# A change to a kernel

A Trainium2 kernel in raw Bass. Each change is traced through the code before it is run; then its result is given, and at the end why.

## The inputs

From the reference program:

~~~python
kernel_name = 'mk_adaln_attn_ffn_d4_seqx_r8_a2a9c1'
~~~

The reference program's inputs, by name, type and shape:

~~~text
x: float32 [4, 256, 256]
fside_BxSxS_0: float32 [4, 256, 256]
cond_512: float32 [4, 64]
L0_cond_w: float32 [256]
L0_cond_u: float32 [256]
L0_attn_w_qkv: float32 [256, 768]
L0_attn_b_qkv: float32 [768]
L0_attn_w_out: float32 [256, 256]
L0_attn_b_out: float32 [256]
L0_cond2_w: float32 [256]
L0_cond2_u: float32 [256]
L0_ffn_gate_w: float32 [16, 256]
L0_ffn_w13: float32 [16, 352, 256]
L0_ffn_w2: float32 [16, 256, 176]
L0_ffn_sw13: float32 [704, 256]
L0_ffn_sw2: float32 [256, 352]
L1_cond_w: float32 [256]
L1_cond_u: float32 [256]
L1_attn_key: float32 [2, 256, 256]
L1_attn_value: float32 [2, 256, 256]
L1_attn_Wqkv: float32 [768, 256]
L1_attn_Wproj: float32 [256, 256]
L1_attn_bproj: float32 [256]
L1_cond2_w: float32 [256]
L1_cond2_u: float32 [256]
L1_ffn_router_w: float32 [8, 256]
L1_ffn_gate_w: float32 [8, 176, 256]
L1_ffn_up_w: float32 [8, 176, 256]
L1_ffn_down_w: float32 [8, 256, 176]
L2_cond_w: float32 [256]
L2_cond_u: float32 [256]
L2_attn_A: float32 [256, 64]
L2_attn_B: float32 [256, 64]
L2_attn_C_w: float32 [256, 256]
L2_attn_C_b: float32 [256]
L2_attn_D_w: float32 [256, 256]
L2_attn_D_b: float32 [256]
L2_attn_log_delta: float32 [256]
L2_cond2_w: float32 [256]
L2_cond2_u: float32 [256]
L2_ffn_w_gate: float32 [1024, 256]
L2_ffn_w_up: float32 [1024, 256]
L2_ffn_w_down: float32 [256, 1024]
L2_ffn_ln_weight: float32 [1024]
L3_cond_w: float32 [256]
L3_cond_u: float32 [256]
L3_attn_Wq: float32 [256, 512]
L3_attn_Wk: float32 [256, 256]
L3_attn_Wv: float32 [256, 256]
L3_attn_Wo: float32 [512, 256]
L3_cond2_w: float32 [256]
L3_cond2_u: float32 [256]
L3_ffn_Wg: float32 [8, 256, 256]
L3_ffn_Wu: float32 [8, 256, 256]
L3_ffn_Wd: float32 [8, 256, 256]
L3_ffn_Ga: float32 [2, 256, 64]
L3_ffn_Gb: float32 [2, 64, 256]
L3_ffn_Ua: float32 [2, 256, 64]
L3_ffn_Ub: float32 [2, 64, 256]
L3_ffn_Da: float32 [2, 256, 64]
L3_ffn_Db: float32 [2, 64, 256]
L3_ffn_Wr: float32 [256, 8]
L3_ffn_temperature: float32 [1]
~~~

## The kernel

This version passes the check below. Parts that the changes do not touch are left out, as marked.

~~~python
from contextlib import ExitStack
import numpy as np
import concourse.bass as bass
from concourse import mybir
F32 = mybir.dt.float32
F32R = mybir.dt.float32r
BF16 = mybir.dt.bfloat16
ALU = mybir.AluOpType
ACT = mybir.ActivationFunctionType
AX = mybir.AxisListType
P = 128
B, T, C = 4, 256, 256
N = B * T
KC = C // P
HALF = N // 2
HEADS, SLOT = 16, 32
GROUPS = HEADS * SLOT // P
CONDS = 8
EXPERT_ROWS = 16
GRANULES = P // EXPERT_ROWS
E30 = float(np.exp(np.float32(30.0)))
MAGIC = float(1.5 * 2 ** 23)
NEG = -1.0e30
CAP = 50.0
L2I = 1024
TILES = N // P
ATTN_COLS = 2 * GROUPS * P + C
G_SLOT = (0, 3, 1, 0, 2, 3, 1, 2)
UNITS = ([(0, 0)] + [u for b in range(B) for u in ((0, b + 1), (1, b)) if u != (0, B)]
# ... lines 30 to 36 stand in the diff
    with ctx:
        def sb(name, shape, dt=F32):
            return ctx.enter_context(nc.sbuf_tensor(name, shape, dt))
        def sem(name):
            return ctx.enter_context(nc.semaphore(name))
        banks = ctx.enter_context(nc.psum_tensor("bank", [P, 8, 512], F32))
        bank = [banks[:, i, :] for i in range(8)]
        x = sb("x", [P, KC, N])
        work = sb("work", [P, 4, N])
        h = work[:, 0:2, :]
        h_hi = sb("h_hi", [P, KC, N], F32R)
        h_lo = sb("h_lo", [P, KC, N], F32R)
        G = sb("G", [P, 4, KC, N])
        side = sb("side", [P, KC, N])
        ek = sb("ek", [P, KC, N])
        ekv = sb("ekv", [P, KC, N])
        wu = sb("wu", [P, 2, KC, CONDS])
        cond_bc = work[:, 3, 0:B * 64].rearrange("p (b d) -> p b d", b=B)
        tf4 = sb("tf4", [P, 4, B])
        ew = sb("ew", [P, 2, KC * CONDS])
        decay = sb("decay", [P, KC, CONDS * B])
        keep = sb("keep", [P, KC, CONDS * B])
        gscale = sb("gscale", [P, 2, B])
        wkv_y = sb("wkv_y", [P, 2, KC, T])
        wkv_e = sb("wkv_e", [P, KC, T])
        wkv_num = sb("wkv_num", [P, KC, T])
        ident = sb("ident", [P, P])
# ... lines 64 to 69 stand in the diff
        turn_bias = sb("turn_bias", [P, 2, GROUPS])
        w_attn = sb("w_attn", [P, KC, ATTN_COLS])
        w_out = sb("w_out", [P, 4, C])
        bias_attn = sb("bias_attn", [P, 8 + KC + KC])
        bias_v = sb("bias_v", [P, C])
        hb = sb("hb", [P, KC, T])
        sum_rows = sb("sum_rows", [P, GROUPS, P])
        sum_pick = sb("sum_pick", [P, GROUPS, P])
        slot_one = sb("slot_one", [P, 1])
        v_sb = sb("v_sb", [P, 2, HEADS * SLOT])
        prob_mem = sb("probs", [P, 8 * 512])
        probs = prob_mem[:, 0:4 * 512].rearrange("p (d k) -> p d k", d=4)
        probs_t = prob_mem[:, 4 * 512:6 * 512].rearrange("p (d k) -> p d k", d=2)
        attn_t = prob_mem[:, 6 * 512:8 * 512].rearrange("p (g t) -> p g t", t=T)
        w_raw = sb("w_raw", [P, 2, 768])
        w_gu_hi = sb("w_gu_hi", [P, 2, 512], F32R)
        w_gu_lo = sb("w_gu_lo", [P, 2, 512], F32R)
        w_d_hi = sb("w_d_hi", [P, 2, 256], F32R)
        w_d_lo = sb("w_d_lo", [P, 2, 256], F32R)
        c_rows = sb("c_rows", [P, 2, N])
        act_s = sb("act_s", [P, 2, 512])
# ... lines 91 to 93 left out
        act_lo = sb("act_lo", [P, 2, 512], F32R)
# ... lines 95 to 109 left out
        qk = c_rows[:, :, :].rearrange("p a (b t) -> p (a b) t", t=T)
        rope_a = act_s[:, 0, :].rearrange("p (g t) -> p g t", g=2)
        rope_b = act_s[:, 1, :].rearrange("p (g t) -> p g t", g=2)
        c_t = prob_mem[0:16, 2 * N:3 * N]
# ... lines 114 to 119 left out
        c_dram = {l: nc.dram_tensor(f"c_{l}", (e, N), F32).ap() for l, e in (("L0", 16), ("L1", 8), ("L3", 8))}
# ... lines 121 to 138 left out
        const_p = sem("const_p")
# ... lines 140 to 152 left out
        def den_dve(dve, o, e=None):
            n, b = UNITS[o]
            tok = slice(b * T, b * T + T)
            e = wkv_e[:, :, :] if e is None else e[:, :, tok]
            dve.wait_ge(wkv_exp, o + 1)
            dve.wait_ge(wkv_bwd, 4 * o + 4)
            dve.scalar_tensor_tensor(out=wkv_num[:, :, :], in0=e, scalar=E30, in1=side[:, :, tok],
# ... lines 160 to 260 left out
            for f in range(2):
                sp.dma_start(w_raw[:, f, :], io["L3_w"][2 * e + f]).then_inc(lora_raw[f], 16)
        def lora_out_sp(sp, e):
            sp.wait_ge(lora_add, 10 * e + 10)
            for f in range(2):
                sp.dma_start(lora_dram[2 * e + f], w_raw[:, f, :]).then_inc(lora_out, 16)
            sp.wait_ge(lora_out, 32 * e + 32)
        def setup_pool(pool):
            pool.memset(ident[:, :], 0.0).then_inc(const_p, 1)
            pool.memset(ident_bf[:, :], 0.0).then_inc(const_p, 1)
            pool.memset(negmask[:, :], 0.0).then_inc(const_p, 1)
            pool.memset(sum_cols[:, :, :], 0.0).then_inc(const_p, 1)
            pool.memset(starts[:, :], 1.0).then_inc(const_p, 1)
            pool.memset(half_c[:, :], -0.5).then_inc(const_p, 1)
            pool.memset(magic_c[:, 0:1], MAGIC).then_inc(const_p, 1)
            pool.memset(magic_c[:, 1:2], -MAGIC).then_inc(const_p, 1)
            pool.memset(floor_c[:, 0:1], -1e-8).then_inc(const_p, 1)
# ... lines 278 to 284 stand in the diff
                pool.affine_select(out=m[:, :], in_=m[:, :], compare_op=ALU.not_equal, fill=1.0, base=0,
                                   pattern=[[-1, P]], channel_multiplier=1).then_inc(const_p, 1)
            sum_pool(pool, 0)
            A0.turn_weights_pool(pool)
            for b in range(1, B):
                tok = slice(b * T, b * T + T)
                pool.wait_ge(setup_a, 5)
                pool.tensor_tensor(ekv[:, :, tok], ek[:, :, tok], side[:, :, tok], ALU.mult).then_inc(setup_p, 1)
            for at in (0, 2 * P):
                m = negmask[:, at:at + P]
                pool.affine_select(out=m, in_=m, compare_op=ALU.is_ge, fill=NEG, base=0,
                                   pattern=[[-1, P]], channel_multiplier=1).then_inc(const_p, 1)
            for g in range(GROUPS):
                pool.memset(sum_cols[:, g, g::GROUPS], 1.0).then_inc(const_p, 1)
                split = sum_rows[:, g, :].rearrange("p (j d) -> p j d", d=SLOT)
                pool.affine_select(out=split, in_=split, compare_op=ALU.not_equal, fill=1.0, base=-g,
                                   pattern=[[-SLOT, P // SLOT], [0, SLOT]], channel_multiplier=1).then_inc(const_p, 1)
                split = sum_pick[:, g, g::GROUPS].rearrange("p (j i) -> p j i", j=P // SLOT)
                pool.affine_select(out=split, in_=split, compare_op=ALU.not_equal, fill=1.0, base=-16,
                                   pattern=[[-SLOT, P // SLOT], [0, SLOT // GROUPS]], channel_multiplier=1).then_inc(const_p, 1)
        def ternary_abs_act(act, i, half):
            if half == 0:
                act.wait_ge(wq_in, 16 * i + 16)
            act.activation(wq_flat[i][:, half * N:half * N + N], wq_raw[:, half * N:half * N + N], ACT.Abs,
# ... lines 309 to 317 left out
        def ternary_round_dve(dve, i, half):
            if half == 0:
                dve.wait_ge(wq_step, 7 * i + 3)
            w = wq_raw[:, half * N:half * N + N]
            dve.tensor_scalar(w, w, wq_stat[:, i, 2:3], MAGIC, ALU.mult, ALU.add).then_inc(wq_step, 1)
        def ternary_clip_dve(dve, i, half):
            dve.wait_ge(wq_step, 7 * i + 4 + half)
            w = wq_raw[:, half * N:half * N + N]
            dve.tensor_scalar(w, w, MAGIC + 1.0, MAGIC - 1.0, ALU.min, ALU.max).then_inc(wq_step, 1)
        def ternary_act(act, i, half):
            act.wait_ge(wq_step, 7 * i + 6 + half)
            a = act.activation(wq_flat[i][:, half * N:half * N + N], wq_raw[:, half * N:half * N + N], ACT.Identity,
# ... lines 330 to 332 left out
        def setup_act(act):
# ... lines 334 to 343 left out
            act.activation(ek[:, :, T:N], ek[:, :, T:N], ACT.Exp).then_inc(setup_a, 1)
# ... lines 345 to 348 left out
            for half in range(2):
                tok = slice(half * HALF, half * HALF + HALF)
                act.activation(work[:, 2:4, tok], x[:, :, tok], ACT.Tanh, scale=0.5).then_inc(n_tanh, 1)
            act.preload_act_table_set("natural_log_exp_and_others")
            act.wait_ge(const_p, 10)
            inv_act(act, 0)
        def setup_dve(dve):
# ... lines 356 to 359 left out
            dve.tensor_scalar(ek[:, :, T:N], side[:, :, T:N], 30.0, None, ALU.min).then_inc(setup_v, 1)
# ... lines 361 to 408 left out
        attn_w = {l: sem(f"{l}_attn_w") for l in ("L0", "L1", "L3")}
# ... lines 410 to 433 left out
        class SoftmaxAttention:
# ... lines 435 to 437 left out
            def __init__(self, name, gate, units, x_ready, x_value, first, causal):
# ... lines 439 to 447 left out
                self.tanh = work[:, 2:4, :] if causal else prob_mem[:, 0:2 * N].rearrange("p (k t) -> p k t", k=KC)
            def mixed(self, b):
                return attn_t if self.causal else work[:, b, :].rearrange("p (g t) -> p g t", t=T)
            def proj_pe(self, pe, b, n):
# ... lines 452 to 458 left out
                if n == 2 and b == 0 and not self.causal:
                    pe.wait_ge(F0.x_done, 4)
# ... lines 461 to 463 left out
                for g in range(2):
                    for kc in range(KC):
                        mm = pe.matmul(to[:, g * T:g * T + T], w_attn[:, kc, (pair * 2 + g) * P:(pair * 2 + g + 1) * P],
                                       self.inputs(b)[:, kc, :], start=(kc == 0), stop=(kc == KC - 1))
                mm.then_inc(n_proj, 1)
            def values_pe(self, pe, b):
                pe.wait_ge(n_added, 4 * (self.first + b) + 1)
                for tt in range(2):
                    for kc in range(KC):
                        mm = pe.matmul(bank[7][:, tt * C:tt * C + C], self.inputs(b)[:, kc, tt * P:tt * P + P],
                                       w_attn[:, kc, 2 * GROUPS * P:ATTN_COLS], start=(kc == 0), stop=(kc == KC - 1))
                mm.then_inc(n_vproj, 1)
            def heads(self, p):
                return ((i, (2 * p + i) // 4, slice(SLOT * ((2 * p + i) % 4), SLOT * ((2 * p + i) % 4) + SLOT)) for i in range(2))
# ... lines 478 to 510 left out
            def scores_t_pe(self, pe, b, g):
# ... lines 512 to 515 left out
                for k, q0, at in self.keys:
                    for j in range(4):
                        rows = slice(SLOT * j, SLOT * j + SLOT)
# ... lines 519 to 562 left out
            def pe(self, pe):
                pe.wait_ge(attn_w[self.name], 32)
                if self.name == "L0":
                    pe.wait_ge(const_p, CONSTS)
# ... lines 567 to 618 left out
            def tanh_act(self, act):
                if not self.causal:
                    for half in range(2):
                        act.wait_ge(self.x_ready, self.x_value + 2 * half)
                        tok = slice(half * HALF, half * HALF + HALF)
                        act.activation(self.tanh[:, :, tok], x[:, :, tok], ACT.Tanh, scale=0.5).then_inc(n_tanh, 1)
# ... lines 625 to 627 left out
            def heads_act(self, act, b, n):
# ... lines 629 to 637 left out
                if pair < 2:
                    a = act.activation(dst, src.rearrange("p (g t) -> p g t", g=2), ACT.Copy, scale=0.25)
# ... lines 640 to 648 left out
            def ctx_act(self, act, b, half):
# ... lines 650 to 653 left out
                act.activation(self.mixed(b)[:, 2 * half:2 * half + 2, :], bank[6].rearrange("p (g t) -> p g t", g=2), ACT.Copy)\
# ... lines 655 to 742 left out
            def turn_weights_pool(self, pool):
                pool.wait_ge(attn_w["L0"], 32)
                w = [w_attn[:, kc, 0:2 * GROUPS * P].rearrange("p (h s) -> p h s", s=SLOT) for kc in range(KC)]
                for kc in range(KC):
                    q, k = w[kc][:, 0:HEADS, :], w[kc][:, HEADS:2 * HEADS, :]
# ... lines 748 to 809 left out
            def dve(self, dve):
                if self.name == "L0":
                    dve.wait_ge(misc_in, 16 * 7)
                    dve.wait_ge(const_p, CONSTS)
# ... lines 814 to 908 left out
        c_copied = sem("c_copied")
# ... lines 910 to 922 left out
        class CappedAttention:
# ... lines 924 to 933 left out
            def values_pe(self, pe, b):
                pe.wait_ge(c_gated, b + 1)
                if b == 1:
                    pe.wait_ge(c_copied, 3)
                if b >= 2:
                    pe.wait_ge(c_normed, 2 * b - 3)
                for tt in range(2):
                    for kc in range(KC):
                        mm = pe.matmul(bank[4][:, tt * C:tt * C + C], hb[:, kc, tt * P:tt * P + P],
                                       w_attn[:, kc, 2 * GROUPS * P:ATTN_COLS], start=(kc == 0), stop=(kc == KC - 1))
                mm.then_inc(c_vproj, 1)
            def heads_pe(self, pe, b, n):
                to = bank[4] if n == 2 else bank[5]
                if n == 0 and b == 1:
                    pe.wait_ge(c_copied, 4)
                if n == 0 and b >= 2:
                    pe.wait_ge(c_normed, 2 * b - 2)
                if n in (1, 3):
                    pe.wait_ge(c_copied, 4 * b + (1 if n == 1 else 2))
# ... lines 953 to 957 left out
                for g in range(2):
                    for kc in range(KC):
                        mm = pe.matmul(to[:, g * T:g * T + T], w_attn[:, kc, (pair * 2 + g) * P:(pair * 2 + g + 1) * P],
                                       hb[:, kc, :], start=(kc == 0), stop=(kc == KC - 1))
                mm.then_inc(c_proj, 1)
            def scores_pe(self, pe, b, g):
# ... lines 964 to 968 left out
                for k, q0, at in self.KEYS:
                    for j in range(4):
                        rows = slice(SLOT * j, SLOT * j + SLOT)
# ... lines 972 to 974 left out
            def mix_pe(self, pe, b, g):
# ... lines 976 to 984 left out
                for k, q0, at in self.KEYS:
                    for j in range(4):
                        rows, v0 = slice(SLOT * j, SLOT * j + SLOT), b % 2 * C + (4 * g + j) // 2 * SLOT
                        pe.matmul(bank[6][rows, q0:T], v_sb[:, k, v0:v0 + SLOT], p[:, j, at:at + T - q0],
                                  start=(k == 0), stop=(k == 1), tile_position=(0, SLOT * j))
                for k, q0, at in self.KEYS:
                    for j in range(4):
                        rows = slice(SLOT * j, SLOT * j + SLOT)
# ... lines 993 to 995 left out
            def spread_pe(self, pe, b):
                pe.wait_ge(c_inv, b + 1)
                for half in range(2):
                    if b < B - 1:
                        pe.wait_ge(c_copied, 4 * (b + 1) + 3 + half)
                    elif half == 0:
# ... lines 1002 to 1015 left out
            def pe(self, pe):
                pe.wait_ge(attn_w["L3"], 32)
# ... lines 1018 to 1051 left out
            def heads_act(self, act, b, n):
# ... lines 1053 to 1056 left out
                act.activation(self.qk[b % 2][:, 2 * pair:2 * pair + 2, :], src.rearrange("p (g t) -> p g t", g=2), ACT.Copy)\
                   .then_inc(c_copied, 1)
# ... lines 1059 to 1067 left out
            def ctx_act(self, act, b, g):
# ... lines 1069 to 1071 left out
                act.activation(self.mixed[b % 2][:, g, :], bank[6][:, 0:T], ACT.Copy).then_inc(c_ctx, 1)
            def act(self, act):
# ... lines 1074 to 1100 left out
                F3.tanh_act(act, 0)
# ... lines 1102 to 1114 left out
            def rope_dve(self, dve, b, n):
# ... lines 1116 to 1121 left out
                dve.wait_ge(c_copied, 4 * b + n + 1)
# ... lines 1123 to 1140 left out
            def dve(self, dve):
# ... lines 1142 to 1170 left out
                F3.gate_h_dve(dve, 0)
                self.norm_dve(dve, B - 1)
                F3.low_h_dve(dve, 0)
# ... lines 1174 to 1192 left out
            sem("ffn_c_turned"),
            sem("ffn_c_copied"),
            sem("ffn_c_out"),
            sem("ffn_x_done"),
        ]
        chunk_sems = [
            sem("ffn_gu_hi"),
            sem("ffn_gu_lo"),
            sem("ffn_d_hi"),
            sem("ffn_d_lo"),
            sem("ffn_gate_mm"),
            sem("ffn_up_mm"),
            sem("ffn_down"),
            sem("ffn_silu"),
            sem("ffn_act_hi"),
            sem("ffn_mul"),
# ... lines 1209 to 1214 stand in the diff
                self.before = before
                self.name, self.gate, self.order, self.plain, self.E, self.rows = name, gate, order, plain, experts, rows
                self.chunks = len(order)
                self.units, self.unit_from, self.x_ready, self.x_value, self.route_at = units, unit_from, x_ready, x_value, route_at
                self.sources = sources
                s = lambda n: sem(f"{name}_ffn_{n}")
                self.tanh, self.gated, self.hi, self.lo, self.logits, self.c_turned, self.c_copied, self.c_out, self.x_done = ffn_sems
                self.r_step, self.r_act = s("r_step"), s("r_act")
                self.w_in, self.c_in = [s("w_in0"), s("w_in1")], [s("c_in0"), s("c_in1")]
# ... lines 1224 to 1229 stand in the diff
                self.logit_bank = bank[7 if name == "L3" else 4]
                self.early = name != "L1"
                first = c_rows[:, 0, :].rearrange("p (k t) -> p k t", k=KC) if name == "L3" else h[:, :, 0:HALF]
                self.h = (first, h[:, :, HALF:N])
            def count(self, p, half):
                return 2 * (self.c0 + p) + half + 1
            def weights(self, p, half):
                return 2 * (self.w0 + p - self.plain) + half + 1
            def pieces(self, p):
                r0 = self.order[p] * P
# ... lines 1240 to 1246 stand in the diff
                    sp.wait_ge(self.gu_lo, self.c0 + p - 1)
                sp.dma_start(w_raw[:, p % 2, :], self.sources(self.order[p])).then_inc(self.w_in[p % 2], 16)
            def load_c(self, sp, p):
                if p >= self.plain + 2:
                    sp.wait_ge(self.weighted, self.weights(p - 2, 1))
                for r0, r1, e in self.pieces(p):
                    sp.dma_start(c_rows[r0:r1, p % 2, :], c_dram[self.name][e].unsqueeze(0).to_broadcast([r1 - r0, N]))\
                      .then_inc(self.c_in[p % 2], 16)
            def prefetch_sp(self, sp):
                if self.before is not None:
                    sp.wait_ge(self.d_lo, self.c0)
                    sp.wait_ge(self.gu_lo, self.c0)
                for p in (0, 1):
                    self.load_w(sp, p)
            def sp(self, sp):
                self.load_w(sp, 2)
                self.load_w(sp, 3)
# ... lines 1264 to 1271 stand in the diff
                    if 4 <= p < self.chunks:
                        self.load_w(sp, p)
                    if self.name == "L0":
                        for i in range(3):
                            if p == TERNARY[i] + 3:
                                wq_sum_sp(sp, i)
                            if p == TERNARY[i] + 4:
                                wq_back_sp(sp, i)
                            if p == TERNARY[i] + 8 and i < 2:
                                wq_load_sp(sp, i + 1)
            def three(self, pe, o, w_hi, w_lo, r_hi, r_lo, start, stop):
# ... lines 1283 to 1305 stand in the diff
                    pe.wait_ge(L.d_lo, L.c0 + p + 1)
                if p == 0 and half == 0:
                    pe.wait_ge(L.r_step, 1 if L.name != "L3" else 2)
                    if not L.plain:
                        pe.wait_ge(L.c_copied, 2 * L.k + 2)
                pe.wait_ge(L.act_lo, L.count(p, half))
                for m in range(KC):
                    w = slice(m * P, m * P + P)
                    mm = L.three(pe, bank[4 + 2 * m + half][:, :], w_d_hi[:, slot, w], w_d_lo[:, slot, w],
                                 act_hi[:, half, :], act_lo[:, half, :], p == 0, p == L.chunks - 1)
                mm.then_inc(L.down, 1)
            def logits_pe(self, pe, half):
                L, E = self, self.E
                pe.wait_ge(L.gated, 2 * L.k + half + 1)
                for i in range(4):
                    tt = 4 * half + i
                    for kc in range(KC):
                        mm = pe.matmul(L.logit_bank[:, tt * E:tt * E + E], L.h[half][:, kc, i * P:i * P + P],
                                       w_route[:, L.route_at, kc, 0:E], start=(kc == 0), stop=(kc == KC - 1))
                if half:
                    mm.then_inc(L.logits, 1)
            def turn_pe(self, pe):
                L, E = self, self.E
                if L.plain:
                    pe.wait_ge(L.act_lo, L.count(1, 0))
                pe.wait_ge(L.r_step, L.route_steps)
                for half in range(2):
                    for tt in range(4):
# ... lines 1334 to 1339 stand in the diff
                if L.early:
                    L.gate_up_pe(pe, 0, 0)
                    L.logits_pe(pe, 1)
                else:
                    L.logits_pe(pe, 1)
                    L.gate_up_pe(pe, 0, 0)
                L.gate_up_pe(pe, 0, 1)
                if L.plain:
                    L.gate_up_pe(pe, 1, 0)
                    L.down_pe(pe, 0, 0)
                    L.gate_up_pe(pe, 1, 1)
                    L.down_pe(pe, 0, 1)
                    L.turn_pe(pe)
                    L.down_pe(pe, 1, 0)
                    pe.wait_ge(L.c_copied, 2 * L.k + 2)
                    L.gate_up_pe(pe, 2, 0)
                    L.gate_up_pe(pe, 2, 1)
                    L.down_pe(pe, 1, 1)
                else:
                    if L.name == "L1":
                        L.turn_pe(pe)
                    L.gate_up_pe(pe, 1, 0)
# ... lines 1362 to 1372 stand in the diff
            def split_gu_act(self, act, p):
                act.wait_ge(self.w_in[p % 2], 16 * (p // 2) + 16)
                if p >= 2:
                    act.wait_ge(self.up_mm, self.count(p - 2, 1))
                act.activation(w_gu_hi[:, p % 2, :], w_raw[:, p % 2, 0:512], ACT.Copy).then_inc(self.gu_hi, 1)
            def split_d_act(self, act, p):
                if p >= 2:
                    act.wait_ge(self.down, self.count(p - 2, 1))
                act.activation(w_d_hi[:, p % 2, :], w_raw[:, p % 2, 512:768], ACT.Copy).then_inc(self.d_hi, 1)
            def silu_act(self, act, p, half):
                act.wait_ge(self.gate_mm, self.count(p, half))
                act.activation(act_s[:, half, :], bank[2 * half][:, :], ACT.Silu).then_inc(self.silu, 1)
            def hi_act(self, act, p, half):
                if p or self.plain:
                    act.wait_ge(self.mul, self.count(p, half))
                else:
                    act.wait_ge(self.weighted, self.weights(p, half))
                if p:
                    act.wait_ge(self.down, self.count(p - 1, half))
                act.activation(act_hi[:, half, :], self.product(p, half), ACT.Copy).then_inc(self.act_hi, 1)
            def extra_act(self, act, p, half):
                unit, i, _ = self.at(p, half)
                if unit is not None and i == 4:
                    scale_act(act, 0, unit)
                    scale_act(act, 1, unit)
                if self.name == "L0":
                    for t in range(3):
                        if p == TERNARY[t]:
                            ternary_abs_act(act, t, half)
                        if p == TERNARY[t] + 5:
                            ternary_act(act, t, half)
            def tanh_act(self, act, half):
# ... lines 1405 to 1411 left out
                act.activation(L.h[half], x[:, :, half * HALF:half * HALF + HALF], ACT.Tanh, scale=0.5).then_inc(L.tanh, 1)
            def split_h_act(self, act, half):
                act.wait_ge(self.gated, 2 * self.k + half + 1)
                act.activation(h_hi[:, :, half * HALF:half * HALF + HALF], self.h[half], ACT.Copy).then_inc(self.hi, 1)
            def act(self, act):
# ... lines 1417 to 1430 left out
                    last.then_inc(wkv_exp, B)
                if not L.early:
                    L.tanh_act(act, 0)
                L.tanh_act(act, 1)
                if not L.early:
                    L.split_h_act(act, 0)
                L.split_h_act(act, 1)
                L.route_act(act)
                L.silu_act(act, 0, 0)
                L.silu_act(act, 0, 1)
                if not L.plain:
                    if L.name == "L1":
                        L.copies_act(act)
                    L.silu_act(act, 1, 0)
                    L.split_gu_act(act, 2)
                    L.silu_act(act, 1, 1)
# ... lines 1447 to 1453 stand in the diff
                    L.hi_act(act, 0, 0)
                    L.silu_act(act, 1, 0)
                    L.split_gu_act(act, 2)
                    L.hi_act(act, 0, 1)
                    L.silu_act(act, 1, 1)
                    L.hi_act(act, 1, 0)
                    L.copies_act(act)
                for p in range(2, n):
                    L.silu_act(act, p, 0)
                    L.split_d_act(act, p)
                    if p + 1 < n:
                        L.split_gu_act(act, p + 1)
                    L.hi_act(act, p - 1, 1)
                    L.extra_act(act, p, 0)
                    L.silu_act(act, p, 1)
                    L.hi_act(act, p, 0)
                    L.extra_act(act, p, 1)
                L.hi_act(act, n - 1, 1)
            def copies_act(self, act):
                L = self
                for half in range(2):
                    act.wait_ge(L.c_turned, 2 * L.k + half + 1)
                    act.activation(c_t[0:L.E, half * HALF:half * HALF + HALF], bank[L.turn_banks[half]][0:L.E, :], ACT.Copy)\
                       .then_inc(L.c_copied, 1)
# ... lines 1478 to 1481 left out
            def gu_pool(self, pool, p):
                pool.wait_ge(self.gu_hi, self.c0 + p + 1)
                pool.tensor_tensor(w_gu_lo[:, p % 2, :], w_raw[:, p % 2, 0:512], w_gu_hi[:, p % 2, :].bitcast(F32), ALU.subtract)\
# ... lines 1485 to 1514 left out
                        scan_dve(dve, True, point - 5, unit)
                    if point == 7:
                        den_dve(dve, unit, G[:, G_SLOT[UNITS[unit][0]], :, :])
                    if point in (8, 9):
                        inv_dve(dve, point - 8, unit)
                if self.name == "L0":
                    for t in range(3):
                        if p == TERNARY[t] + 3 and half + k == 0:
                            ternary_scale_dve(dve, t)
                        if p == TERNARY[t] + 3 and k == 1:
                            ternary_round_dve(dve, t, half)
                        if p == TERNARY[t] + 4 and k == 1:
                            ternary_clip_dve(dve, t, half)
            def product(self, p, half):
                return bank[2 * half + 1][:, :] if p or self.plain else act_m[:, half, :]
            def weigh_dve(self, dve, p, half):
# ... lines 1531 to 1543 stand in the diff
                    dve.wait_ge(L.up_mm, L.count(p, half))
                else:
                    dve.wait_ge(L.weighted, L.weights(p, half))
                dve.wait_ge(L.silu, L.count(p, half))
                dve.tensor_tensor(L.product(p, half), bank[2 * half + 1][:, :], act_s[:, half, :], ALU.mult).then_inc(L.mul, 1)
            def lo_dve(self, dve, p, half):
                L = self
                dve.wait_ge(L.act_hi, L.count(p, half))
                dve.tensor_tensor(act_lo[:, half, :], L.product(p, half), act_hi[:, half, :].bitcast(F32), ALU.subtract)\
                   .then_inc(L.act_lo, 1)
            def gate_h_dve(self, dve, half):
                L = self
                dve.wait_ge(L.tanh, 2 * L.k + half + 1)
                dve.wait_ge(g_done, UNITS.index((L.gate, 2 * half + 1)) + 1)
                dve.scalar_tensor_tensor(out=L.h[half], in0=L.h[half], scalar=1.0,
                                         in1=G[:, G_SLOT[L.gate], :, half * HALF:half * HALF + HALF],
                                         op0=ALU.add, op1=ALU.mult).then_inc(L.gated, 1)
            def low_h_dve(self, dve, half):
                L, tok = self, slice(half * HALF, half * HALF + HALF)
                dve.wait_ge(L.gated, 2 * L.k + half + 1)
                dve.wait_ge(L.hi, 2 * L.k + half + 1)
                dve.tensor_tensor(h_lo[:, :, tok], L.h[half], h_hi[:, :, tok].bitcast(F32), ALU.subtract).then_inc(L.lo, 1)
            def dve(self, dve):
# ... lines 1567 to 1577 left out
                if L.plain:
# ... lines 1579 to 1607 left out
                for half in range(2):
                    dve.wait_ge(L.down, L.count(L.chunks - 1, half))
                    for m in range(KC):
                        xs = x[:, m, half * HALF:half * HALF + HALF]
                        dve.tensor_tensor(xs, bank[4 + 2 * m + half][:, :], xs, ALU.add).then_inc(L.x_done, 1)
            def tab(self, i):
                return route[:, i, 0:TILES * self.E].rearrange("p (t e) -> p t e", e=self.E)
            def done(self, dve, ins):
# ... lines 1616 to 1629 left out
            def count_dve(self, dve, out, src):
                reset = starts[:, 0:128] if self.E == 16 else starts[:, 128:192]
                self.done(dve, dve.tensor_tensor_scan(route[:, out, 0:TILES * self.E], reset, route[:, src, 0:TILES * self.E],
                                                      0.0, ALU.mult, ALU.add))
            def route0_dve(self, dve):
                L, do, tb = self, lambda ins: self.done(dve, ins), self.tab
# ... lines 1636 to 1638 left out
                if L.name == "L3":
# ... lines 1640 to 1653 left out
                elif L.name == "L1":
# ... lines 1655 to 1679 left out
            def route1_dve(self, dve):
                L, do, tb = self, lambda ins: self.done(dve, ins), self.tab
# ... lines 1682 to 1690 left out
                elif L.name == "L3":
# ... lines 1692 to 1702 left out
            def route2_dve(self, dve):
                L, do, tb = self, lambda ins: self.done(dve, ins), self.tab
                if L.name == "L3":
# ... lines 1706 to 1714 left out
            def route_act(self, act):
# ... lines 1716 to 1719 left out
                elif L.name == "L1":
# ... lines 1721 to 1729 left out
            def route_steps(self):
                return dict(L0=24, L1=15, L3=39)[self.name]
# ... lines 1732 to 1738 left out
        C_B, D_B, LOG_DELTA, DECAY, AB = (slice(KC * i, KC * i + KC) for i in range(5))
        def mixer_pe(pe):
            pe.wait_ge(cd_w, 16)
            for half in range(2):
                tok = slice(half * HALF, half * HALF + HALF)
                pe.wait_ge(mixer_gated, half + 1)
                for m in range(KC):
                    for col, first in ((C, 4), (0, 0)):
                        if half == 0 and first == 0:
                            pe.wait_ge(lora_add, 10)
                        for kc in range(KC):
                            mm = pe.matmul(bank[first + 2 * m + half][:, :], w_attn[:, kc, col + m * P:col + m * P + P],
                                           h[:, kc, tok], start=(kc == 0), stop=(kc == KC - 1))
                        mm.then_inc(mixer_mm, 1)
        def mixer_act(act):
            for half in range(2):
                tok = slice(half * HALF, half * HALF + HALF)
                act.wait_ge(F1.x_done, 6 + 2 * half)
                act.activation(h[:, :, tok], x[:, :, tok], ACT.Tanh, scale=0.5).then_inc(mixer_tanh, 1)
            act.activation(scan_c[:, DECAY], scan_c[:, LOG_DELTA], ACT.Sigmoid, scale=-1.0).then_inc(mixer_sig, 1)
            for half in range(2):
                for m in range(KC):
# ... lines 1761 to 1763 left out
                    act.activation(c_rows[:, m, half * HALF:half * HALF + HALF], bank[4 + 2 * m + half][:, :], ACT.Sigmoid,
                                   bias=scan_c[:, D_B][:, m:m + 1]).then_inc(mixer_sig, 1)
        def mixer_gate_dve(dve, half):
            tok = slice(half * HALF, half * HALF + HALF)
            dve.wait_ge(mixer_tanh, half + 1)
            dve.scalar_tensor_tensor(out=h[:, :, tok], in0=h[:, :, tok], scalar=1.0, in1=G[:, G_SLOT[4], :, tok],
                                     op0=ALU.add, op1=ALU.mult).then_inc(mixer_gated, 1)
        def mixer_dve(dve):
# ... lines 1772 to 1774 left out
            for half in range(2):
                tok = slice(half * HALF, half * HALF + HALF)
                for m in range(KC):
# ... lines 1778 to 1781 left out
                    dve.scalar_tensor_tensor(out=c_rows[:, m, tok], in0=bank[2 * m + half][:, :], scalar=scan_c[:, C_B][:, m:m + 1],
                                             in1=c_rows[:, m, tok], op0=ALU.add, op1=ALU.mult).then_inc(mixer_step, 1)
                dve.wait_ge(mixer_step, 2 + 6 * half + 2)
                for b in (2 * half, 2 * half + 1):
                    for m in range(KC):
                        dve.tensor_tensor_scan(h[:, m, b * T:b * T + T], scan_c[:, DECAY][:, m:m + 1].to_broadcast([P, T]),
                                               c_rows[:, m, b * T:b * T + T], 0.0, ALU.mult, ALU.add).then_inc(mixer_step, 1)
# ... lines 1789 to 1826 left out
        def bit_tanh_act(act, half):
            tok = slice(half * HALF, half * HALF + HALF)
            act.wait_ge(mixer_x, 4 * half + 4)
            act.activation(h[:, :, tok], x[:, :, tok], ACT.Tanh, scale=0.5).then_inc(bit_tanh, 1)
        def bit_gate_dve(dve, half):
            tok = slice(half * HALF, half * HALF + HALF)
            dve.wait_ge(bit_tanh, half + 1)
            dve.scalar_tensor_tensor(out=h[:, :, tok], in0=h[:, :, tok], scalar=1.0, in1=G[:, G_SLOT[5], :, tok],
                                     op0=ALU.add, op1=ALU.mult).then_inc(bit_gated, 1)
        def bit_pe(pe):
            for half in range(2):
                pe.wait_ge(bit_gated, half + 1)
                for tt in range(4 * half, 4 * half + 4):
                    for kc in range(KC):
                        mm = pe.transpose(bank[BIT_BANKS[tt // 2]][:, (tt % 2) * C + kc * P:(tt % 2) * C + kc * P + P],
                                          h[:, kc, tt * P:tt * P + P], ident[:, :])
                    if tt % 2:
                        mm.then_inc(bit_turned, 1)
            def turn_q(half):
                pe.wait_ge(bit_q, half + 1)
                for kc in range(KC):
                    for i in range(4):
                        mm = pe.transpose(bank[4 + half][:, :].bitcast(BF16)[:, kc * HALF + i * P:kc * HALF + i * P + P],
                                          hq_bf[:, half * 4 + i, kc * P:kc * P + P], ident_bf[:, :])
# ... lines 1851 to 1853 left out
            def gate_up(t):
# ... lines 1855 to 1858 left out
                for n, w, done in ((0, wq_g, bit_gate), (1, wq_u, bit_up)):
                    for half in range(2):
                        for kc in range(KC):
                            mm = pe.matmul(bank[2 * n + half][:, :], hq_t[:, kc, DSZ(t * P, P)], w[:, kc, half * 512:half * 512 + 512],
                                           start=(kc == 0), stop=(kc == KC - 1))
                        mm.then_inc(done, 1)
# ... lines 1865 to 1887 left out
        def bit_act(act):
            bit_tanh_act(act, 1)
            def copy_q(half):
                act.wait_ge(bit_q_turned, half + 1)
                act.activation(hq_t[:, :, half * HALF:half * HALF + HALF],
                               bank[4 + half][:, :].bitcast(BF16).rearrange("p (k t) -> p k t", k=KC), ACT.Copy).then_inc(bit_q_copied, 1)
            copy_q(0)
            def silu(t):
# ... lines 1896 to 1903 left out
            def tile(t, ahead):
# ... lines 1905 to 1909 left out
                act.activation(h2_t[:, :, :].rearrange("p a b -> p (a b)"), bank[4][:, :].bitcast(BF16), ACT.Copy).then_inc(bit_q2_copied, 1)
# ... lines 1911 to 1915 left out
            tile_loop(act, silu, tile)
# ... lines 1917 to 1920 left out
        def bit_dve(dve):
            def scales(half):
                at, base = slice(4 * half, 4 * half + 4), 11 * half
# ... lines 1924 to 1996 left out
        A1 = SoftmaxAttention("L1", 2, ((16, 17), (18, 19), (20, 21), (22, 23)), F0.x_done, 2, B, False)
# ... lines 1998 to 2000 left out
        F3 = Experts("L3", 7, list(range(16)), 0, 8, 256, [], 0, c_x_done, B, 2,
                     lambda c: lora_dram[c] if c < 4 else io["L3_w"][c], F1, 2)
        out_done = sem("out_done")
        block = ctx.enter_context(nc.Block())
        @block.sync
        def _(sp):
# ... lines 2007 to 2009 left out
            sp.dma_start(w_attn[:, :, :], io["L1_w_attn"]).then_inc(attn_w["L1"], 16)
            sp.dma_start(w_out[:, :, :], io["L1_w_out"]).then_inc(attn_w["L1"], 16)
            F0.sp(sp)
            F1.prefetch_sp(sp)
            sp.wait_ge(n_out, 2 * B)
            sp.dma_start(w_attn[:, :, 0:2 * C], io["L2_cd"]).then_inc(cd_w, 16)
            sp.dma_start(ln_bc, io["L2_ln"].unsqueeze(0).to_broadcast([P, L2I])).then_inc(ln_in, 16)
            F1.sp(sp)
            sp.wait_ge(F1.d_lo, F1.c0 + F1.chunks)
            sp.wait_ge(F1.gu_lo, F1.c0 + F1.chunks)
            lora_sp(sp, 0)
            lora_out_sp(sp, 0)
            lora_sp(sp, 1)
            sp.wait_ge(mixer_mm, 8)
            sp.dma_start(w_attn[:, :, :], io["L3_w_attn"]).then_inc(attn_w["L3"], 16)
            sp.dma_start(w_out[:, :, :], io["L3_w_out"]).then_inc(attn_w["L3"], 16)
# ... lines 2026 to 2034 stand in the diff
            A0.act(act)
            F0.act(act)
            A1.act(act)
            F1.act(act)
            mixer_act(act)
            bit_act(act)
            A3.act(act)
            F3.act(act)
        @block.vector
        def _(dve):
            setup_dve(dve)
            A0.dve(dve)
            F0.dve(dve)
            A1.dve(dve)
            F1.dve(dve)
            mixer_gate_dve(dve, 0)
# ... lines 2051 to 2055 left out
            F3.dve(dve)
        @block.tensor
        def _(pe):
# ... lines 2059 to 2066 left out
            F3.pe(pe)
        @block.gpsimd
        def _(pool):
# ... lines 2070 to 2076 left out
            F3.pool(pool)
# ... lines 2078 to 2083 left out
def expert_chunks(gate, up, down):
# ... lines 2085 to 2087 left out
    for n, w in enumerate((gate, up)):
# ... lines 2089 to 2101 left out
        half = dims // 2
# ... lines 2103 to 2105 left out
def kernel(**inputs):
# ... lines 2107 to 2111 left out
    arrays["x"] = halves(v["x"].reshape(N, C).T)
    arrays["side"] = halves(v["fside_BxSxS_0"].reshape(N, C).T)
# ... lines 2114 to 2147 left out
    half = 176
# ... lines 2149 to 2163 left out
    out = nc.dram_tensor("out", (P, KC, N), F32, kind="ExternalOutput").ap()
# ... lines 2165 to 2167 left out
    return np.ascontiguousarray(y.transpose(1, 0, 2).reshape(C, N).T.reshape(B, T, C))
~~~

## The check

Each version is built for the chip and then run in the instruction-level simulator with its race detector on. The run must end, and the outputs must be finite and agree with the reference within bounds. A version can fail by a data race, a semaphore race, a deadlock, NaN or inf, wrong values, a read of memory that it has not written, or a refusal by the build. The simulator fills memory that was never written with NaN and refuses most reads of bytes that still belong to an earlier tile.

## Change 1, to the kernel above

~~~diff
--- before.py
+++ after.py
@@ -30,7 +30,7 @@
          + [(n, b) for n in (2, 3) for b in range(B)] + [(n, b) for b in range(B) for n in (4, 5)]
          + [(n, b) for n in (6, 7) for b in range(B)])
 TERNARY = (2, 10, 18)
-CONSTS = 30
+CONSTS = 31
 DSZ = bass.ds
 def build(nc, io, out):
     ctx = ExitStack()
@@ -64,6 +64,7 @@
         ident_bf = sb("ident_bf", [P, P], BF16)
         negmask = sb("negmask", [P, 3 * P], BF16)
         starts = sb("starts", [P, 3 * 64])
+        one_row = sb("one_row", [1, P])
         rope = sb("rope", [P, 4, T])
         turn_tab = sb("turn_tab", [P, 2, T])
         turn_rows = sb("turn_rows", [P, 2])
@@ -278,7 +279,8 @@
             pool.memset(floor_c[:, 1:2], 1e-8).then_inc(const_p, 1)
             pool.memset(sum_rows[:, :, :], 0.0).then_inc(const_p, 1)
             pool.memset(sum_pick[:, :, :], 0.0).then_inc(const_p, 1)
-            pool.wait_ge(const_p, 12)
+            pool.memset(one_row[:, :], 1.0).then_inc(const_p, 1)
+            pool.wait_ge(const_p, 13)
             pool.memset(starts[:, 0:128:16], 0.0).then_inc(const_p, 1)
             pool.memset(starts[:, 128:192:8], 0.0).then_inc(const_p, 1)
             for m in (ident, ident_bf):
@@ -1209,6 +1211,9 @@
             sem("ffn_act_lo"),
             sem("ffn_weighted"),
         ]
+        FIRST_BANKS = (7, 5)
+        first_mm = sem("first_mm")
+        first_copied = sem("first_copied")
         class Experts:
             PERIOD = 10
             def __init__(self, name, gate, order, plain, experts, rows, units, unit_from, x_ready, x_value, route_at, sources, before, k):
@@ -1224,6 +1229,7 @@
                 (self.gu_hi, self.gu_lo, self.d_hi, self.d_lo, self.gate_mm, self.up_mm, self.down, self.silu, self.act_hi,
                  self.mul, self.act_lo, self.weighted) = chunk_sems
                 self.k = k
+                self.loaded = 2 if name == "L3" else plain
                 self.c0 = before.c0 + before.chunks if before is not None else 0
                 self.w0 = before.w0 + before.chunks - before.plain if before is not None else 0
                 self.turn_banks = (0, 1) if plain else (5, 6)
@@ -1240,7 +1246,7 @@
                 return [(max(e * self.rows, r0) - r0, min((e + 1) * self.rows, r0 + P) - r0, e)
                         for e in range(self.E) if e * self.rows < r0 + P and (e + 1) * self.rows > r0]
             def c_loads(self, p):
-                return 16 * sum(len(self.pieces(q)) for q in range(self.plain, p + 1) if q % 2 == p % 2)
+                return 16 * sum(len(self.pieces(q)) for q in range(self.loaded, p + 1) if q % 2 == p % 2)
             def load_w(self, sp, p):
                 if p >= 2:
                     sp.wait_ge(self.d_lo, self.c0 + p - 1)
@@ -1264,8 +1270,8 @@
                 sp.wait_ge(self.c_copied, 2 * self.k + 2)
                 sp.dma_start(c_dram[self.name], c_t[0:self.E, :]).then_inc(self.c_out, 16)
                 sp.wait_ge(self.c_out, 16 * self.k + 16)
-                for p in (0, 1):
-                    self.load_c(sp, self.plain + p)
+                for p in range(self.loaded, self.plain + 2):
+                    self.load_c(sp, p)
                 for p in range(3, self.chunks + 1):
                     if p > self.plain + 2:
                         self.load_c(sp, p - 1)
@@ -1283,23 +1289,32 @@
                 pe.matmul(o, w_hi, r_hi, start=start, stop=False)
                 pe.matmul(o, w_lo, r_hi, start=False, stop=False)
                 return pe.matmul(o, w_hi, r_lo, start=False, stop=stop)
-            def gate_up_pe(self, pe, p, half):
-                L, slot = self, p % 2
+            def gate_pe(self, pe, p, half):
+                L = self
                 if half == 0:
                     pe.wait_ge(L.gu_lo, L.c0 + p + 1)
                 if p:
-                    pe.wait_ge(L.mul, L.count(p - 1, half))
+                    pe.wait_ge(L.silu, L.count(p - 1, half))
                 else:
                     pe.wait_ge(L.lo, 2 * L.k + half + 1)
+                L.rows_pe(pe, p, half, 0).then_inc(L.gate_mm, 1)
+            def up_pe(self, pe, p, half):
+                L = self
+                if p:
+                    pe.wait_ge(L.mul, L.count(p - 1, half))
+                if p > (0 if L.plain else 1):
+                    pe.wait_ge(L.act_lo, L.count(p - 1, half))
+                L.rows_pe(pe, p, half, 1).then_inc(L.up_mm, 1)
+            def rows_pe(self, pe, p, half, n):
                 tok = slice(half * HALF, half * HALF + HALF)
-                for n, done in enumerate((L.gate_mm, L.up_mm)):
-                    if n and p > (0 if L.plain else 1):
-                        pe.wait_ge(L.act_lo, L.count(p - 1, half))
-                    for kc in range(KC):
-                        w = slice((2 * n + kc) * P, (2 * n + kc) * P + P)
-                        mm = L.three(pe, bank[2 * half + n][:, :], w_gu_hi[:, slot, w], w_gu_lo[:, slot, w],
-                                     h_hi[:, kc, tok], h_lo[:, kc, tok], kc == 0, kc == KC - 1)
-                    mm.then_inc(done, 1)
+                for kc in range(KC):
+                    w = slice((2 * n + kc) * P, (2 * n + kc) * P + P)
+                    mm = self.three(pe, bank[2 * half + n][:, :], w_gu_hi[:, p % 2, w], w_gu_lo[:, p % 2, w],
+                                    h_hi[:, kc, tok], h_lo[:, kc, tok], kc == 0, kc == KC - 1)
+                return mm
+            def gate_up_pe(self, pe, p, half):
+                self.gate_pe(pe, p, half)
+                self.up_pe(pe, p, half)
             def down_pe(self, pe, p, half):
                 L, slot = self, p % 2
                 if half == 0:
@@ -1334,6 +1349,15 @@
                         mm = pe.transpose(bank[L.turn_banks[half]][0:E, tt * P:tt * P + P],
                                           route[:, 0, (half * 4 + tt) * E:(half * 4 + tt + 1) * E], ident[:, :])
                     mm.then_inc(L.c_turned, 1)
+            def first_weights_pe(self, pe):
+                pe.wait_ge(self.c_copied, 2 * self.k + 2)
+                for half in range(2):
+                    pe.matmul(bank[FIRST_BANKS[half]][:, :], one_row[0:1, :], c_t[0:1, half * HALF:half * HALF + HALF],
+                              start=True, stop=True).then_inc(first_mm, 1)
+            def first_weights_act(self, act, half):
+                act.wait_ge(first_mm, half + 1)
+                act.activation(c_rows[:, 1, half * HALF:half * HALF + HALF], bank[FIRST_BANKS[half]][:, :], ACT.Copy)\
+                   .then_inc(first_copied, 1)
             def pe(self, pe):
                 L = self
                 L.logits_pe(pe, 0)
@@ -1362,11 +1386,19 @@
                     L.gate_up_pe(pe, 1, 1)
                     if L.name == "L3":
                         L.turn_pe(pe)
+                    L.gate_pe(pe, 2, 0)
+                    if L.name == "L3":
+                        L.first_weights_pe(pe)
+                    L.gate_pe(pe, 2, 1)
                     L.down_pe(pe, 0, 0)
+                    if L.name == "L3":
+                        pe.wait_ge(first_copied, 2)
                     L.down_pe(pe, 0, 1)
                 for p in range(3 if L.plain else 2, L.chunks):
                     for half in range(2):
-                        L.gate_up_pe(pe, p, half)
+                        if p > 2:
+                            L.gate_pe(pe, p, half)
+                        L.up_pe(pe, p, half)
                         L.down_pe(pe, p - 1, half)
                 for half in range(2):
                     L.down_pe(pe, L.chunks - 1, half)
@@ -1447,7 +1479,11 @@
                     if L.name == "L3":
                         L.copies_act(act)
                     L.hi_act(act, 0, 0)
+                    if L.name == "L3":
+                        L.first_weights_act(act, 0)
                     L.hi_act(act, 0, 1)
+                    if L.name == "L3":
+                        L.first_weights_act(act, 1)
                     L.extra_act(act, 1, 0)
                     L.hi_act(act, 1, 0)
                 else:
@@ -1531,13 +1567,20 @@
                 L, m = self, self.product(p, half)
                 if p < L.plain:
                     return
-                if half == 0:
-                    dve.wait_ge(L.c_in[p % 2], L.c_loads(p))
+                weights = c_rows[:, p % 2, half * HALF:half * HALF + HALF]
+                if p >= L.loaded:
+                    if half == 0:
+                        dve.wait_ge(L.c_in[p % 2], L.c_loads(p))
+                elif p == 0:
+                    dve.wait_ge(first_mm, half + 1)
+                    weights = bank[FIRST_BANKS[half]][:, :]
+                else:
+                    dve.wait_ge(first_copied, half + 1)
                 if p:
                     dve.wait_ge(L.up_mm, L.count(p, half))
                 else:
                     dve.wait_ge(L.mul, L.count(p, half))
-                dve.tensor_tensor(m, m, c_rows[:, p % 2, half * HALF:half * HALF + HALF], ALU.mult).then_inc(L.weighted, 1)
+                dve.tensor_tensor(m, m, weights, ALU.mult).then_inc(L.weighted, 1)
             def mul_dve(self, dve, p, half):
                 L = self
                 if p == 0 or p < L.plain:
@@ -2026,9 +2069,12 @@
             lora_out_sp(sp, 1)
             F3.prefetch_sp(sp)
             F3.sp(sp)
-            sp.wait_ge(F3.x_done, 12)
-            sp.dma_start(out, x[:, :, :]).then_inc(out_done, 16)
-            sp.wait_ge(out_done, 16)
+            sp.wait_ge(F3.x_done, 10)
+            sp.dma_start(out[:, :, 0:HALF], x[:, :, 0:HALF]).then_inc(out_done, 16)
+            for m in range(KC):
+                sp.wait_ge(F3.x_done, 11 + m)
+                sp.dma_start(out[:, m, HALF:N], x[:, m, HALF:N]).then_inc(out_done, 16)
+            sp.wait_ge(out_done, 48)
         @block.scalar
         def _(act):
             setup_act(act)
~~~

### Trace

1. The hunks, in the diff's order:
 - `CONSTS` goes from 30 to 31; semaphore `const_p`.
 - `one_row` is new: SBUF `[1, P]`, F32.
 - The setup on Pool gains a memset of `one_row`, and its wait goes from 12 to 13.
 - `FIRST_BANKS = (7, 5)`, `first_mm` and `first_copied` are new.
 - `self.loaded` is 2 for L3, else `plain`; `c_loads` and the first `load_c` loop start at it.
 - `gate_up_pe` splits into `gate_pe`, `up_pe` and `rows_pe`. The gate wait on `mul(p-1)` becomes one on `silu(p-1)`; the `mul` wait moves to the up half.
 - `first_weights_pe` writes banks 7 and 5; `first_weights_act` copies them to `c_rows[:, 1]`.
 - The PE order for experts that are not plain issues `gate_pe(2, 0)` and `gate_pe(2, 1)` early; the loop skips the gate at p = 2.
 - The ACT order for L3 places the two copies after `hi_act(0, 0)` and `hi_act(0, 1)`.
 - `weigh_dve` takes its weights from a bank at p = 0 and from `c_rows` slot 1 at p = 1 in L3.
 - The output DMA splits into three; `out_done` goes to 48.

2. Constants. Twelve memsets precede the first wait in the old code, and the new one makes 13. The total of 30 rises to 31 with `CONSTS`. The `const_p` wait of 10 in `setup_act` precedes the new memset in program order, so its meaning is unchanged. `one_row` takes 512 bytes. It is written by Pool and read by PE in L3, far after `pe.wait_ge(const_p, CONSTS)` in L0. This closes.

3. Operands of the broadcast matmul. `one_row[0:1, :]` and `c_t[0:1, ...]` are both F32 SBUF from partition 0, with K = 1, M = 128 and N = 512. The output is 512 fp32, one whole bank, with `start=True`. `c_t` row 0 is written by `copies_act`, and `pe.wait_ge(self.c_copied, 2 * self.k + 2)` covers both halves. Legal and ordered.

4. Do banks 7 and 5 collide with other users? Bank 7 is L3's logit bank; routing has read it before `turn_pe` passes `r_step`. Bank 5 is a turn bank, and its read is complete once `c_copied` arrives. DVE reads bank 7 in `weigh_dve(0, 0)`. ACT reads bank 7 only after `hi_act(0, 0)`, which waits `weighted(0, 0)`. Bank 5 works likewise through `hi_act(0, 1)`. The Trainium skill's PSUM page counts read against read on one bank as a collision, and these waits keep the pair apart. `down_pe(0, 0)` writes banks 4 and 6. `down_pe(0, 1)` writes 5 and 7 after `first_copied` 2 and after `act_lo(0, 1)`, which is later than the DVE reads. This closes.

5. `c_rows`. For L3, `range(2, 2)` is empty, so the first load is `load_c(2)` in the trip p = 3. It waits `weighted(0, 1)` and writes slot 0. `c_loads(2)` counts q = 2 only, giving 16, which matches one piece of 256-row experts. `load_c(3)` writes slot 1 after `weighted(1, 1)`, which follows the ACT write through `first_copied` and the DVE read. L0 has plain 3, so `range(3, 5)` is the old pair; L1 keeps `loaded` = `plain`. This closes.

6. The gate banks under the new wait. `gate_pe(p, half)` writes `bank[2 * half]`. Its earlier reader is `silu_act(p-1, half)`, and `pe.wait_ge(L.silu, L.count(p - 1, half))` covers it. DVE's product reads `bank[2 * half + 1]`, guarded in `up_pe` by `mul` and `act_lo`. The banks close.

7. What else rested on the old `mul` wait? `silu_act` is printed whole: `act.wait_ge(self.gate_mm, self.count(p, half))`, then a write of `act_s[:, half, :]`. The reader is `mul_dve`, with `act_s[:, half, :]` as its second input. Formerly `gate_mm(p, half)` implied `mul(p-1, half)`, so the buffer was free. Now it implies only `silu(p-1, half)`. Does another wait on ACT replace it?
 - Middle and last trips, p ≥ 2: `silu_act(p, 0)` follows `hi_act(p-1, 0)` on ACT, which waits `mul(p-1, 0)`. `silu_act(p, 1)` follows `hi_act(p-1, 1)` in the same trip. Both are ordered.
 - Plain L0, p = 1: `hi_act(0, 0)` precedes `silu_act(1, 0)` and `hi_act(0, 1)` precedes `silu_act(1, 1)`, each waiting `mul`. Ordered.
 - Not plain, p = 1: ACT runs `silu(0, 0)`, `silu(0, 1)`, then `silu(1, 0)`, `split_gu_act(2)`, `silu(1, 1)`, and only later `hi_act(0, 0)`. No ACT wait on `mul` stands between.

8. Follow L3, half 1. PE runs `gate_up(0, 1)`, `gate(1, 0)`, `up(1, 0)`, `gate(1, 1)`, `up(1, 1)`, and then `turn_pe`. `up(1, 0)` waits `mul(0, 0)`. `gate(1, 1)` waits `silu(0, 1)`. The wait for `mul(0, 1)` first appears in `up(1, 1)`, after `gate_mm(1, 1)` has been issued. So ACT may start `silu(1, 1)`, overwriting `act_s[:, 1, :]`, while DVE has not performed `mul(0, 1)`, which reads the same bytes.

9. Could another path order it? `split_gu_act(2)` waits `up_mm(0, 1)`, PE's product and not DVE's. Its `w_in` wait leads to SP's `load_w(2)`, which waits `d_lo` and `gu_lo`, Pool's splitting of weights. `gu_lo` follows `gu_hi` from ACT. `turn_pe` and `c_copied` come after `silu(1, 1)` in L3. DVE's order in lines 1579 to 1607 is left out. However, `mul(0, 1)` needs `up_mm(0, 1)`, which PE issues only after `lo` for both halves and after the logits. Therefore no earlier DVE signal that PE consumes can stand behind `mul(0, 1)`, apart from `mul` itself. Half 0 has the same gap at `gate(1, 0)`, unless the hidden order puts `mul(0, 0)` ahead of `low_h_dve(1)`. In L1, `turn_pe` and `copies_act` come before `gate_up(1, 0)`, so that case rests on left-out lines.

10. Deadlock. In L3, `first_weights_pe` needs `c_copied`, from `copies_act` after `silu(1, 1)`, whose gate PE has already issued; `turn_pe` is also earlier. `gate_pe(2, 0)` needs `gu_lo` of chunk 2, and ACT issues `split_gu_act(2)` before `silu(1, 1)`. No cycle shows.

11. Output. `x_done` counts 8 before F3; half 0 gives 9 and 10, half 1 gives 11 and 12. The waits 10, 11, 12 match the slices, and three DMAs give 48. This closes.

12. Ranking. The only fault found is the write-after-read on `act_s`, between ACT's `silu_act(1, 1)` and DVE's `mul_dve(0, 1)` in L3, with half 0 likely alongside. It is a missing order whatever the timing, which a race detector should report. The forecast is a data race.

Verdict before the run: it fails with a data race (chance of passing: 6 in 100).

### Result

The version failed with a data race.

~~~text
RaceCondition: Single-core race (core 0)
WRITE(act_s) without proper synchronization with prior op READ(act_s) which is DVE instruction #785, but this WRITE is only synchronized with DVE instructions through #784.
Prior Instruction I-3569 : DVE TensorTensor wait:S[ffn_silu]>=51 out=[dt.float32@work_set+2048:[[4096, 128], [1, 512]]] in=[dt.float32@bank_set+512:[[4096, 128], [1, 512]], dt.float32@act_s_set:[[1024, 128], [1, 512]]] op=AluOpType.mult  update:S[ffn_mul]++1
Current Instruction I-1258 : ACT Activation wait:S[ffn_gate_mm]>=53 out=[dt.float32@act_s_set:[[1024, 128], [1, 512]]] in=[dt.float32@bank_set:[[4096, 128], [1, 512]], 0, 1, 0] func=ActivationFunctionType.Silu  update:S[ffn_silu]++1
~~~

## Trying a fix

Steps 7 to 9 found it. `ffn_silu` 51 is DVE's `mul_dve(0, 0)` (#785); `ffn_gate_mm` 53 is ACT's `silu_act(1, 0)`, likely in L1. `gate_pe`'s `silu` wait lost the order. A `mul` wait in `silu_act` supplies it for every layer and half, and keeps the early gates.

~~~diff
--- before.py
+++ after.py
@@ -1414,4 +1414,6 @@
             def silu_act(self, act, p, half):
                 act.wait_ge(self.gate_mm, self.count(p, half))
+                if p:
+                    act.wait_ge(self.mul, self.count(p - 1, half))
                 act.activation(act_s[:, half, :], bank[2 * half][:, :], ACT.Silu).then_inc(self.silu, 1)
             def hi_act(self, act, p, half):
~~~

The ACT write of `act_s` now follows DVE's read of the same half. `mul(p-1, half)` needs only the earlier `silu`, the up product and, past p = 0, the weights, and the old `gate_mm` already implied it, so no new cycle is expected. From p = 2 the wait repeats one in `hi_act`. The remaining risk is a second race hidden behind this one, in the broadcast banks or in left-out lines. Chance of passing: 84 in 100.

The patched version passed the check.

The pass confirms that the `mul` wait orders the `act_s` overwrite and adds no deadlock; it does not prove each hunk alone, and the patched version was not run on a chip. It cures the fault: the overlap of `silu_act(1, half)` with `mul_dve(0, half)` that it takes away in the layers that are not plain is the race itself. Restoring PE's `mul` wait in `gate_pe` for every p above 0 would not do: in L3 `gate_pe(2, 0)` would wait for `mul(1, 0)`, which needs `weighted(1, 0)` and so `first_copied`, and that needs `first_weights_pe`, which PE issues only after `gate_pe(2, 0)`. That is a deadlock. The forecast's "past p = 0, the weights" fails for L0's plain chunks 1 and 2: `p < L.plain` waits `up_mm`.

## Why change 1 failed

The deciding rule, from the Trainium skill's architecture overview, is that engines run in parallel and only semaphores order them. Before the change, PE's wait for `L.mul` ahead of the gate matmuls protected `act_s`: their `gate_mm` carried the order on to ACT. On a chip ACT could therefore overwrite the SiLU values before DVE reads them; not run.

The trace in hindsight. The forecast was right. Step 7 decided it, with the list of ACT's waits for experts that are not plain at p = 1.

Steps 8 and 12 followed the fault in L3, half 1; the reported pair is half 0, likely in L1. Step 9 left L1 open because it "rests on left-out lines", and hedged half 0 on a hidden DVE order. The result shows that no such order existed for the reported pair. A race in L3 was not reported by the failing run, so it is likely only; the patched version's wait covers it. The pass also agrees, in the simulator, with the closings on banks, `c_rows`, deadlock and output.

To carry over. When a wait that gates one engine's matmuls is weakened to free their PSUM bank, list every buffer that a consumer of their completion semaphore writes, and check that each earlier reader of those buffers is still ordered, above all in the first trips, where the later waits do not yet stand in between.
